# Rescheduling the first chunk: how many weight splits precede each field transpose, and when the next chunk's transposes are interleaved

A Trainium2 kernel in raw Bass, reviewed for correctness before it was run.

## The reference

~~~python
import numpy as np
import jax
import jax.numpy as jnp
def _softmax(x, axis=-1):
    return jax.nn.softmax(x, axis=axis)
def _gelu(x):
    return jax.nn.gelu(x, approximate=True)
def _silu(x):
    return jax.nn.silu(x)
def _sigmoid(x):
    return jax.nn.sigmoid(x)
def _layernorm(x, axis=-1, eps=1e-05):
    m = jnp.mean(x, axis=axis, keepdims=True)
    v = jnp.var(x, axis=axis, keepdims=True)
    return (x - m) / jnp.sqrt(v + eps)
def _scatter_add(tgt, idx, src, axis=0):
    return tgt.at[idx].add(src)
def _segment_sum(src, seg, n):
    return jax.ops.segment_sum(src, seg, n)
kernel_name = 'mk_dlrm_tower_d1_rec_r8_158832'
def setup_inputs(seed: int=0):
    np.random.seed(seed)
    _w = jnp.asarray
    def _rec_inputs():
        import jax
        import jax.numpy as jnp
        _tk = jax.random.key(seed)
        dense_ctx = jax.random.normal(jax.random.fold_in(_tk, 190), (2048, 16), jnp.float32)
        ids = jnp.stack([jax.random.randint(jax.random.fold_in(_tk, 200 + f), (2048,), 0, v, jnp.int32) for f, v in enumerate([125000, 1000, 12500, 1000, 125000, 1250, 125000, 1250, 1000, 1000, 1000, 1000, 1000, 1000, 1000, 1250, 1250, 12500, 1000, 1000, 1250, 1000, 1000, 1250, 12500, 12500, 12500, 1250, 1000, 1000, 12500, 1250, 12500, 1250, 1250, 1250, 1250, 1250, 1250, 1250])], axis=1)
        tbl_0 = 0.05 * jax.random.normal(jax.random.fold_in(_tk, 500 + 0), (125000, 64), jnp.float32)
        tbl_1 = 0.05 * jax.random.normal(jax.random.fold_in(_tk, 500 + 1), (1000, 64), jnp.float32)
        tbl_2 = 0.05 * jax.random.normal(jax.random.fold_in(_tk, 500 + 2), (12500, 64), jnp.float32)
        tbl_3 = 0.05 * jax.random.normal(jax.random.fold_in(_tk, 500 + 3), (1000, 64), jnp.float32)
        tbl_4 = 0.05 * jax.random.normal(jax.random.fold_in(_tk, 500 + 4), (125000, 64), jnp.float32)
        tbl_5 = 0.05 * jax.random.normal(jax.random.fold_in(_tk, 500 + 5), (1250, 64), jnp.float32)
        tbl_6 = 0.05 * jax.random.normal(jax.random.fold_in(_tk, 500 + 6), (125000, 64), jnp.float32)
        tbl_7 = 0.05 * jax.random.normal(jax.random.fold_in(_tk, 500 + 7), (1250, 64), jnp.float32)
        tbl_8 = 0.05 * jax.random.normal(jax.random.fold_in(_tk, 500 + 8), (1000, 64), jnp.float32)
        tbl_9 = 0.05 * jax.random.normal(jax.random.fold_in(_tk, 500 + 9), (1000, 64), jnp.float32)
        tbl_10 = 0.05 * jax.random.normal(jax.random.fold_in(_tk, 500 + 10), (1000, 64), jnp.float32)
        tbl_11 = 0.05 * jax.random.normal(jax.random.fold_in(_tk, 500 + 11), (1000, 64), jnp.float32)
        tbl_12 = 0.05 * jax.random.normal(jax.random.fold_in(_tk, 500 + 12), (1000, 64), jnp.float32)
        tbl_13 = 0.05 * jax.random.normal(jax.random.fold_in(_tk, 500 + 13), (1000, 64), jnp.float32)
        tbl_14 = 0.05 * jax.random.normal(jax.random.fold_in(_tk, 500 + 14), (1000, 64), jnp.float32)
        tbl_15 = 0.05 * jax.random.normal(jax.random.fold_in(_tk, 500 + 15), (1250, 64), jnp.float32)
        tbl_16 = 0.05 * jax.random.normal(jax.random.fold_in(_tk, 500 + 16), (1250, 64), jnp.float32)
        tbl_17 = 0.05 * jax.random.normal(jax.random.fold_in(_tk, 500 + 17), (12500, 64), jnp.float32)
        tbl_18 = 0.05 * jax.random.normal(jax.random.fold_in(_tk, 500 + 18), (1000, 64), jnp.float32)
        tbl_19 = 0.05 * jax.random.normal(jax.random.fold_in(_tk, 500 + 19), (1000, 64), jnp.float32)
        tbl_20 = 0.05 * jax.random.normal(jax.random.fold_in(_tk, 500 + 20), (1250, 64), jnp.float32)
        tbl_21 = 0.05 * jax.random.normal(jax.random.fold_in(_tk, 500 + 21), (1000, 64), jnp.float32)
        tbl_22 = 0.05 * jax.random.normal(jax.random.fold_in(_tk, 500 + 22), (1000, 64), jnp.float32)
        tbl_23 = 0.05 * jax.random.normal(jax.random.fold_in(_tk, 500 + 23), (1250, 64), jnp.float32)
        tbl_24 = 0.05 * jax.random.normal(jax.random.fold_in(_tk, 500 + 24), (12500, 64), jnp.float32)
        tbl_25 = 0.05 * jax.random.normal(jax.random.fold_in(_tk, 500 + 25), (12500, 64), jnp.float32)
        tbl_26 = 0.05 * jax.random.normal(jax.random.fold_in(_tk, 500 + 26), (12500, 64), jnp.float32)
        tbl_27 = 0.05 * jax.random.normal(jax.random.fold_in(_tk, 500 + 27), (1250, 64), jnp.float32)
        tbl_28 = 0.05 * jax.random.normal(jax.random.fold_in(_tk, 500 + 28), (1000, 64), jnp.float32)
        tbl_29 = 0.05 * jax.random.normal(jax.random.fold_in(_tk, 500 + 29), (1000, 64), jnp.float32)
        tbl_30 = 0.05 * jax.random.normal(jax.random.fold_in(_tk, 500 + 30), (12500, 64), jnp.float32)
        tbl_31 = 0.05 * jax.random.normal(jax.random.fold_in(_tk, 500 + 31), (1250, 64), jnp.float32)
        tbl_32 = 0.05 * jax.random.normal(jax.random.fold_in(_tk, 500 + 32), (12500, 64), jnp.float32)
        tbl_33 = 0.05 * jax.random.normal(jax.random.fold_in(_tk, 500 + 33), (1250, 64), jnp.float32)
        tbl_34 = 0.05 * jax.random.normal(jax.random.fold_in(_tk, 500 + 34), (1250, 64), jnp.float32)
        tbl_35 = 0.05 * jax.random.normal(jax.random.fold_in(_tk, 500 + 35), (1250, 64), jnp.float32)
        tbl_36 = 0.05 * jax.random.normal(jax.random.fold_in(_tk, 500 + 36), (1250, 64), jnp.float32)
        tbl_37 = 0.05 * jax.random.normal(jax.random.fold_in(_tk, 500 + 37), (1250, 64), jnp.float32)
        tbl_38 = 0.05 * jax.random.normal(jax.random.fold_in(_tk, 500 + 38), (1250, 64), jnp.float32)
        tbl_39 = 0.05 * jax.random.normal(jax.random.fold_in(_tk, 500 + 39), (1250, 64), jnp.float32)
        _rk = jax.random.fold_in(_tk, 7)
        W_top1 = 0.0354441 * jax.random.normal(jax.random.fold_in(_tk, 801), (796, 512), jnp.float32)
        W_top2 = 0.0441942 * jax.random.normal(jax.random.fold_in(_tk, 802), (512, 256), jnp.float32)
        W_top3 = 0.0625 * jax.random.normal(jax.random.fold_in(_tk, 803), (256, 1), jnp.float32)
        b_top1 = jnp.zeros((512,), jnp.float32)
        b_top2 = jnp.zeros((256,), jnp.float32)
        return (dense_ctx, ids, tbl_0, tbl_1, tbl_2, tbl_3, tbl_4, tbl_5, tbl_6, tbl_7, tbl_8, tbl_9, tbl_10, tbl_11, tbl_12, tbl_13, tbl_14, tbl_15, tbl_16, tbl_17, tbl_18, tbl_19, tbl_20, tbl_21, tbl_22, tbl_23, tbl_24, tbl_25, tbl_26, tbl_27, tbl_28, tbl_29, tbl_30, tbl_31, tbl_32, tbl_33, tbl_34, tbl_35, tbl_36, tbl_37, tbl_38, tbl_39, W_top1, b_top1, W_top2, b_top2, W_top3)
    dense_ctx, ids, tbl_0, tbl_1, tbl_2, tbl_3, tbl_4, tbl_5, tbl_6, tbl_7, tbl_8, tbl_9, tbl_10, tbl_11, tbl_12, tbl_13, tbl_14, tbl_15, tbl_16, tbl_17, tbl_18, tbl_19, tbl_20, tbl_21, tbl_22, tbl_23, tbl_24, tbl_25, tbl_26, tbl_27, tbl_28, tbl_29, tbl_30, tbl_31, tbl_32, tbl_33, tbl_34, tbl_35, tbl_36, tbl_37, tbl_38, tbl_39, W_top1, b_top1, W_top2, b_top2, W_top3 = _rec_inputs()
    def _L0_rec_setup():
        import jax, jax.numpy as jnp
        import numpy as np
        def _pair_indices(num_fields):
            i_idx, j_idx = np.triu_indices(num_fields, k=1)
            return (jnp.asarray(i_idx), jnp.asarray(j_idx))
        key = jax.random.key(seed)
        k1, k2 = jax.random.split(key)
        B, F, D = (256, 40, 64)
        P = F * (F - 1) // 2
        x = jax.random.normal(k1, (B, F, D), dtype=jnp.float32)
        W = jax.random.normal(k2, (P, D, D), dtype=jnp.float32) * (1.0 / np.sqrt(D))
        return {'x': x, 'W': W}
    _L0_rec_all = _L0_rec_setup()
    _L0_rec_in = {k: v for k, v in _L0_rec_all.items() if k in ('W',)}
    del _L0_rec_all
    return {'dense_ctx': dense_ctx, 'ids': ids, 'tbl_0': tbl_0, 'tbl_1': tbl_1, 'tbl_2': tbl_2, 'tbl_3': tbl_3, 'tbl_4': tbl_4, 'tbl_5': tbl_5, 'tbl_6': tbl_6, 'tbl_7': tbl_7, 'tbl_8': tbl_8, 'tbl_9': tbl_9, 'tbl_10': tbl_10, 'tbl_11': tbl_11, 'tbl_12': tbl_12, 'tbl_13': tbl_13, 'tbl_14': tbl_14, 'tbl_15': tbl_15, 'tbl_16': tbl_16, 'tbl_17': tbl_17, 'tbl_18': tbl_18, 'tbl_19': tbl_19, 'tbl_20': tbl_20, 'tbl_21': tbl_21, 'tbl_22': tbl_22, 'tbl_23': tbl_23, 'tbl_24': tbl_24, 'tbl_25': tbl_25, 'tbl_26': tbl_26, 'tbl_27': tbl_27, 'tbl_28': tbl_28, 'tbl_29': tbl_29, 'tbl_30': tbl_30, 'tbl_31': tbl_31, 'tbl_32': tbl_32, 'tbl_33': tbl_33, 'tbl_34': tbl_34, 'tbl_35': tbl_35, 'tbl_36': tbl_36, 'tbl_37': tbl_37, 'tbl_38': tbl_38, 'tbl_39': tbl_39, 'W_top1': W_top1, 'b_top1': b_top1, 'W_top2': W_top2, 'b_top2': b_top2, 'W_top3': W_top3, 'L0_rec_W': _L0_rec_in['W']}
def reference(dense_ctx, ids, tbl_0, tbl_1, tbl_2, tbl_3, tbl_4, tbl_5, tbl_6, tbl_7, tbl_8, tbl_9, tbl_10, tbl_11, tbl_12, tbl_13, tbl_14, tbl_15, tbl_16, tbl_17, tbl_18, tbl_19, tbl_20, tbl_21, tbl_22, tbl_23, tbl_24, tbl_25, tbl_26, tbl_27, tbl_28, tbl_29, tbl_30, tbl_31, tbl_32, tbl_33, tbl_34, tbl_35, tbl_36, tbl_37, tbl_38, tbl_39, W_top1, b_top1, W_top2, b_top2, W_top3, L0_rec_W):
    import jax
    import jax.numpy as jnp
    def _L0_rec_ref(x, W):
        import jax, jax.numpy as jnp
        import numpy as np
        def _pair_indices(num_fields):
            i_idx, j_idx = np.triu_indices(num_fields, k=1)
            return (jnp.asarray(i_idx), jnp.asarray(j_idx))
        B, F, D = x.shape
        i_idx, j_idx = _pair_indices(F)
        vi = x[:, i_idx, :]
        vj = x[:, j_idx, :]
        viW = jnp.einsum('bpd,pde->bpe', vi, W)
        out = jnp.einsum('bpe,bpe->bp', viW, vj)
        return out
    e = jnp.stack([tbl_0[ids[:, 0]], tbl_1[ids[:, 1]], tbl_2[ids[:, 2]], tbl_3[ids[:, 3]], tbl_4[ids[:, 4]], tbl_5[ids[:, 5]], tbl_6[ids[:, 6]], tbl_7[ids[:, 7]], tbl_8[ids[:, 8]], tbl_9[ids[:, 9]], tbl_10[ids[:, 10]], tbl_11[ids[:, 11]], tbl_12[ids[:, 12]], tbl_13[ids[:, 13]], tbl_14[ids[:, 14]], tbl_15[ids[:, 15]], tbl_16[ids[:, 16]], tbl_17[ids[:, 17]], tbl_18[ids[:, 18]], tbl_19[ids[:, 19]], tbl_20[ids[:, 20]], tbl_21[ids[:, 21]], tbl_22[ids[:, 22]], tbl_23[ids[:, 23]], tbl_24[ids[:, 24]], tbl_25[ids[:, 25]], tbl_26[ids[:, 26]], tbl_27[ids[:, 27]], tbl_28[ids[:, 28]], tbl_29[ids[:, 29]], tbl_30[ids[:, 30]], tbl_31[ids[:, 31]], tbl_32[ids[:, 32]], tbl_33[ids[:, 33]], tbl_34[ids[:, 34]], tbl_35[ids[:, 35]], tbl_36[ids[:, 36]], tbl_37[ids[:, 37]], tbl_38[ids[:, 38]], tbl_39[ids[:, 39]]], axis=1)
    z = _L0_rec_ref(e, L0_rec_W)
    z = z.reshape(z.shape[0], -1)
    h = jnp.concatenate([z, dense_ctx], axis=1)
    h = jnp.maximum(h @ W_top1 + b_top1, 0.0)
    h = jnp.maximum(h @ W_top2 + b_top2, 0.0)
    y = h @ W_top3
    return y
_drawn_inputs = setup_inputs
def setup_inputs(seed=0):
    import zlib
    import numpy as np
    out = dict(_drawn_inputs(seed))
    spreads = {'b_top1': (0.0, 0.1), 'b_top2': (0.0, 0.1)}
    factors = {}
    for name, (base, spread) in spreads.items():
        noise = np.random.default_rng([zlib.crc32(name.encode()), seed]).standard_normal(out[name].shape)
        drawn = base * np.exp(spread * noise) if base else spread * noise
        out[name] = jnp.asarray(drawn.astype(out[name].dtype))
    for name, factor in factors.items():
        out[name] = (out[name] * factor).astype(out[name].dtype)
    return out
~~~

## The kernel before

This version passed the check below.

~~~python
import concourse.bass as bass
from concourse import mybir
from contextlib import ExitStack
BATCH, FIELDS, DIM = 2048, 40, 64
PAIRS = FIELDS * (FIELDS - 1) // 2
DENSE, H1, H2 = 16, 512, 256
VOCAB = [125000, 1000, 12500, 1000, 125000, 1250, 125000, 1250, 1000, 1000, 1000, 1000, 1000, 1000, 1000,
         1250, 1250, 12500, 1000, 1000, 1250, 1000, 1000, 1250, 12500, 12500, 12500, 1250, 1000, 1000,
         12500, 1250, 12500, 1250, 1250, 1250, 1250, 1250, 1250, 1250]
P = 128
CB = 512
CHUNKS = BATCH // CB
SUB = CB // P
T = FIELDS // 2
ROW_F = 8
ROW_I = P // ROW_F
ROW_T = T - ROW_F // 2
def step_list(blocks, rows):
    steps, visits = [], []
    for lo, hi in blocks:
        ks = [2 * i + h for j in range(T // 4) for i in (j, T // 2 - 1 - j) for h in (0, 1)] if hi == T else range(hi)
        for k in ks:
            first, v = len(steps), len(visits)
            if k % 2 and k > lo:
                steps.append(("half", v, k - 1, None))
                visits[-1][2] = first
            by_row = rows and 2 * k + 1 < ROW_I
            full = [("full", v, k, t) for t in range(max(lo, k + 1), ROW_T if by_row else hi)]
            if by_row:
                apart = (len(full) - 2) // 4
                for h in (0, 1):
                    if len(steps) % 2:
                        steps.append(full.pop(0))
                    for a in (0, 1):
                        steps += [("row", v, k, (h, a))] + full[:apart]
                        full = full[apart:]
            steps += full
            visits.append([k, first, len(steps) - 1])
    return steps, visits
N = T * T // 2
ZSTEPS = 32
Z_ORDER = [0, 1, 2, 3, 6, 4, 5]
ZG = len(Z_ORDER)
ZTWO = 2
DENSE_BLOCK, DENSE_ROW = 5, 96
LASTK = DENSE_ROW + DENSE
WS = 5
WSLOTS = N // WS
WRING = 4
RAWRING = 3
WCOLS = 2 * P
HALF = WS * WCOLS // 2
SPLIT_BEFORE = [4, 7, 10, 12, 14]
XRING = 4
GRING = 4
PRING = 4
UBUF = 3
TSTEPS = T // 2
STAGE_LAG = 2
LAG = 2
M1, M2 = H1 // P, H2 // P
TOP_GROUPS = M1 + M2 + 1
W12_AT = [10, 17, 22, 26]
TOP_AT = list(range(2, 80, 5)) + list(range(80, 146, 3))
def pair(i, j):
    return i * FIELDS - i * (i + 1) // 2 + (j - i - 1)
TOPS = ([(1, m, q, q == Z_ORDER[-1]) for m in range(M1) for q in Z_ORDER] +
        [(2, m, q, q == M1 - 1) for m in range(M2) for q in range(M1)] +
        [(3, 0, q, q == M2 - 1) for q in range(M2)])
class Plan:
    def __init__(self, first, prefetch):
        self.first = first
        self.steps, self.visits = (step_list([(0, 4), (4, 8), (8, 12), (12, T)], False) if first else
                                   step_list([(0, T)], True))
        self.columns = [n for n, s in enumerate(self.steps) if s[0] != "row"]
        self.rows = [n for n, s in enumerate(self.steps) if s[0] == "row"]
        self.batches = len(self.columns) // 2
        self.groups = -(-len(self.columns) // ZSTEPS)
        self.places = []
        pair_at = None
        for n, s in enumerate(self.steps):
            if s[0] == "row" and s[3][1] == 0:
                pair_at = [n, n + 1]
                self.places.append(pair_at)
            elif s[0] == "row":
                self.places.append(pair_at)
                pair_at = None
            else:
                self.places.append([n + 1] if pair_at else [n])
        self.free_after = [max(n for n in range(N) if set(self.places[n]) & set(range(x * WS, x * WS + WS)))
                           for x in range(WSLOTS)]
        assert self.groups == (ZG if first else ZG - 1) and len(self.columns) % PRING == 0
        assert len(self.steps) == N and len(self.visits) % XRING == 0
        out = []
        tops = [] if first else list(TOPS)
        own = 0
        staged = 0 if first else 2
        split = loaded = 0
        later = []
        own_at = {21: 4, 30: 5, 43: 6, 53: 7, 63: 8, 72: 9}
        ahead = [86 + 11 * i if first else 24 + 17 * i for i in range(TSTEPS)]
        queue = [(t, e) for t in range(GRING) for e in (0, 1)] if prefetch else []
        summed = 0
        def take_later(n):
            while later and later[0][0] <= n:
                out.append(later.pop(0)[1])
        def need(t):
            nonlocal own, split, loaded
            while first and own <= t // 2:
                while own < len(SPLIT_BEFORE) and split < SPLIT_BEFORE[own]:
                    out.extend([("split", split), ("split low", split)])
                    split += 1
                    if loaded < WRING:
                        out.append(("load", loaded))
                        loaded += 1
                out.append(("transpose", 0, own))
                own += 1
        for n, (kind, v, k, t) in enumerate(self.steps):
            need(k + 1 if kind == "half" else t)
            if n in own_at:
                need(2 * own_at[n])
            take_later(n)
            more = True
            while staged <= v or more and staged < len(self.visits) and (
                    staged < XRING or self.visits[staged - XRING][2] < n) and (
                    not first or self.visits[staged][0] // 2 < own):
                more = False
                out.append(("stage", 0, staged))
                room = self.visits[staged][1] - n
                low = n + (min(STAGE_LAG, room // 3) if first else 0)
                later.append((low, ("low", 0, staged)))
                later.append((low + (min(2, room // 3) if first else min(8, room // 2)), ("spread", 0, staged)))
                staged += 1
            while later and staged > 0 and any(o[2] <= v for _, o in later if o[0] != "split low"):
                out.append(later.pop(0)[1])
            assert staged > v
            take_later(n)
            while first and split < WSLOTS and (split - 8) * WS <= n:
                out += [("split", split), ("split low", split)]
                split += 1
            while first and loaded < WSLOTS and (loaded - WRING + 1) * WS <= n:
                assert loaded < split
                out.append(("load", loaded))
                loaded += 1
            if n in TOP_AT and tops:
                out.append(("top", tops.pop(0)))
            out.append(("pairs", n))
            if prefetch and n in ahead:
                i = ahead.index(n)
                while queue and queue[0][0] <= 2 * i + 1:
                    out.append(("gather",) + queue.pop(0))
                out.append(("transpose", 1, i))
                queue += [(t, e) for t in (2 * i + GRING, 2 * i + GRING + 1) if t < T for e in (0, 1)]
            if queue and (not first and n % 4 == 0 or first and own == TSTEPS and (n % 3 == 0 or queue[0][0] < GRING)):
                out.append(("gather",) + queue.pop(0))
            if kind == "row":
                out.append(("reduce", n))
            if summed < self.batches and self.columns[2 * summed + 1] + LAG <= n:
                self.add_sum(out, summed)
                summed += 1
        assert staged == len(self.visits) and not later and not queue and not tops
        for j in range(summed, self.batches):
            self.add_sum(out, j)
        if prefetch:
            out += [("stage", 1, 0), ("low", 1, 0), ("stage", 1, 1), ("low", 1, 1), ("spread", 1, 0), ("spread", 1, 1)]
        out.append(("last z",))
        self.order = out
        uses = [o for o in out if o[0] in ("pairs", "transpose", "turn")]
        self.buffer = {o: i % UBUF for i, o in enumerate(uses)}
        self.before = {o: uses[i - UBUF] if i >= UBUF else None for i, o in enumerate(uses)}
    def add_sum(self, out, j):
        out.append(("sum", j))
        if self.rows and j + 1 == Z_ORDER.index(6) * ZSTEPS // 2:
            assert [o for o in out if o[0] == "reduce"][-1][1] == self.rows[-1]
            out.append(("turn",))
    def block(self, g):
        order = [q for q in Z_ORDER if q != 6 or not self.rows]
        return order[g]
    def z_place(self, m, h):
        g = m // ZSTEPS
        s = 2 * (m - g * ZSTEPS) + h
        ways = 3 if g == self.groups - 1 else 4
        return g, s % ways, s // ways
    def z_rows(self):
        out = []
        for m, n in enumerate(self.columns):
            kind, _, k, t = self.steps[n]
            for h in (0, 1):
                g, c, q = self.z_place(m, h)
                row = self.block(g) * P + 32 * c + 2 * q
                if kind == "half":
                    out.append((row + 1, pair(2 * (k + h), 2 * (k + h) + 1)))
                else:
                    out += [(row + e, pair(2 * k + h, 2 * t + e)) for e in (0, 1)]
        for n in self.rows:
            _, _, k, h = self.steps[n]
            i = 2 * k + h[0]
            out += [(6 * P + ROW_F * i + f, pair(i, FIELDS - ROW_F + f)) for f in range(ROW_F)]
        return out
FIRST, MIDDLE, LAST = Plan(True, True), Plan(False, True), Plan(False, False)
def slot_pieces():
    where = {(s[0],) + s[2:]: MIDDLE.places[i][0] for i, s in enumerate(MIDDLE.steps)}
    pieces = []
    for n, (kind, _, k, t) in enumerate(FIRST.steps):
        if (kind, k, t) in where:
            pieces.append((where[kind, k, t] * WCOLS, WCOLS, n * WCOLS))
        else:
            pieces += [(where["row", k, (h, 0)] * WCOLS + (t - ROW_T) * P, P, n * WCOLS + h * P) for h in (0, 1)]
    slots = [[] for _ in range(WSLOTS)]
    for at, size, source in sorted(pieces):
        slot, at = slots[at // (WS * WCOLS)], at % (WS * WCOLS)
        if slot and slot[-1][0] + slot[-1][1] == at and slot[-1][2] + slot[-1][1] == source:
            slot[-1] = (slot[-1][0], slot[-1][1] + size, slot[-1][2])
        else:
            slot.append((at, size, source))
    return slots
SLOT_PIECES = slot_pieces()
def loads_until(c, s):
    if isinstance(c, int) and c == 0:
        return s // WRING + 1
    return (WSLOTS // WRING + (c - 1) * sum(len(SLOT_PIECES[x]) for x in range(s % WRING, WSLOTS, WRING)) +
            sum(len(SLOT_PIECES[x]) for x in range(s % WRING, s + 1, WRING)))
def sums_before(c):
    if isinstance(c, int) and c == 0:
        return 0
    return FIRST.batches + (c - 1) * MIDDLE.batches
def visits_before(c):
    if isinstance(c, int) and c == 0:
        return 0
    return len(FIRST.visits) + (c - 1) * T
def pair_tower(nc, ids, tables, w_pairs, dense, w1, b1, w2, b2, w3, y):
    f32, f32r = mybir.dt.float32, mybir.dt.float32r
    i32, u32 = mybir.dt.int32, mybir.dt.uint32
    ALU = mybir.AluOpType
    ACT = mybir.ActivationFunctionType
    ctx = ExitStack()
    with ctx:
        def sb(name, shape, dt=f32):
            return ctx.enter_context(nc.sbuf_tensor(name, shape, dt))
        def sem(name):
            return ctx.enter_context(nc.semaphore(name))
        w_split = nc.dram_tensor("w_split", (P, N * WCOLS), f32, kind="Internal").ap()
        weights = sb("weights", [P, WRING, WS * WCOLS], f32r)
        staged = sb("staged", [P, XRING, 2, 2, CB], f32r)
        index_now = sb("index_now", [P, SUB * FIELDS], i32)
        gathered = sb("gathered", [P, GRING, SUB, 2 * DIM])
        emb = sb("emb", [P, 2 * T, CB])
        last_fields = sb("last_fields", [P, SUB, ROW_F * DIM])
        prod = sb("prod", [P, PRING, 2, CB])
        row_prod = sb("row_prod", [P, 2, ROW_F * DIM])
        row_sums = sb("row_sums", [P, SUB, P])
        z = sb("z", [P, ZG + ZTWO, CB])
        top_space = sb("top_space", [P, (M1 + 1) * CB + 2 * ZG * P])
        h1 = top_space[:, 0:M1 * CB].rearrange("p (m n) -> p m n", m=M1)
        ysb = top_space[0:1, M1 * CB:(M1 + 1) * CB]
        w12s = top_space[:, (M1 + 1) * CB:].rearrange("p (b q n) -> p b q n", b=2, q=ZG)
        raw = top_space[:, 0:RAWRING * HALF].rearrange("p (r n) -> p r n", r=RAWRING)
        high = top_space[:, RAWRING * HALF:2 * RAWRING * HALF].rearrange("p (r n) -> p r n", r=RAWRING)
        h2 = z[:, 3:3 + M2, :]
        w3s = sb("w3s", [P, M2])
        b1s = sb("b1s", [P, M1])
        b2s = sb("b2s", [P, M2])
        ident = sb("ident", [P, P])
        band = sb("band", [P, 62])
        u = ctx.enter_context(nc.psum_tensor("u", [P, UBUF, 2, CB], f32))
        zacc = ctx.enter_context(nc.psum_tensor("zacc", [P, CB], f32))
        tacc = ctx.enter_context(nc.psum_tensor("tacc", [P, CB], f32))
        index_loaded = sem("index_loaded")
        small_loaded = sem("small_loaded")
        w12_loaded = [sem(f"w12_loaded{i}") for i in (0, 1)]
        dense_loaded = sem("dense_loaded")
        ident_made = sem("ident_made")
        band_made = sem("band_made")
        raw_loaded = [sem(f"raw_loaded{i}") for i in range(RAWRING)]
        high_ready = sem("high_ready")
        split_ready = sem("split_ready")
        w_stored = [sem(f"w_stored{i}") for i in range(RAWRING)]
        w_loaded = [sem(f"w_loaded{i}") for i in range(WRING)]
        rows_gathered = [sem(f"rows_gathered{i}") for i in range(GRING)]
        rows_transposed = sem("rows_transposed")
        emb_ready = sem("emb_ready")
        last_kept = sem("last_kept")
        rows_reduced = sem("rows_reduced")
        rows_turned = sem("rows_turned")
        x_high = sem("x_high")
        x_low_first = sem("x_low_first")
        x_low_rest = sem("x_low_rest")
        staged_ready = sem("staged_ready")
        u_ready = sem("u_ready")
        prod_ready = sem("prod_ready")
        sums_done = sem("sums_done")
        z_copied = sem("z_copied")
        top_ready = sem("top_ready")
        top_copied = sem("top_copied")
        out_stored = sem("out_stored")
        block = ctx.enter_context(nc.Block())
        def emb_base(c, ahead):
            if isinstance(c, int):
                return (c + ahead) % 2 * T
            return (c - 1) * T if ahead else (2 - c) * T
        def z_block(c, ago, q):
            if q >= ZTWO:
                return z[:, q, :]
            if isinstance(c, int):
                return z[:, q + ZG * ((c - ago) % 2), :]
            place = (c - 1) * ZG + q if ago else (2 - c) * ZG + q
            return z[:, bass.ds(place, 1), :].rearrange("p o n -> p (o n)")
        def top_group(item):
            layer, m, _, _ = item
            return {1: 0, 2: M1, 3: M1 + M2}[layer] + m
        def last_accumulator(item):
            return (tacc[:, :], u[:, 0, 0, :], u[:, 0, 1, :])[top_group(item) % 3]
        def alone(engine, c):
            if not isinstance(c, int):
                engine.nop(nofuse=True)
        def chunks(engine, body):
            body(0, FIRST)
            with engine.Fori(1, CHUNKS - 1) as c:
                body(c, MIDDLE)
            body(CHUNKS - 1, LAST)
        def low_parts(engine, c, ahead, v, plan):
            k = MIDDLE.visits[v][0] if ahead else plan.visits[v][0]
            engine.wait_ge(x_high, visits_before(c + ahead) + v + 1)
            alone(engine, c)
            for e in (0, 1):
                own = slice(e * DIM, (e + 1) * DIM)
                x = emb[own, bass.ds(emb_base(c, ahead) + k, 1), :].rearrange("p o n -> p (o n)")
                ins = engine.tensor_tensor(staged[own, v % XRING, e, 1, :], x,
                                           staged[own, v % XRING, e, 0, :].bitcast(f32), ALU.subtract)
            ins.then_inc(x_low_first if plan is FIRST and not ahead else x_low_rest, 1)
        def split_low(engine, s):
            engine.wait_ge(high_ready, s + 1)
            engine.tensor_tensor(raw[:, s % RAWRING, :], raw[:, s % RAWRING, :], high[:, s % RAWRING, :],
                                 ALU.subtract).then_inc(split_ready, 1)
        @block.sync
        def _(sp):
            def load_raw(s):
                if s >= RAWRING:
                    sp.wait_ge(w_stored[s % RAWRING], (s // RAWRING) * 32)
                sp.dma_start(raw[:, s % RAWRING, :], w_pairs[:, s * HALF:(s + 1) * HALF]
                             ).then_inc(raw_loaded[s % RAWRING], 16)
            for s in range(RAWRING):
                load_raw(s)
            sp.dma_start(w3s[:, :], w3).then_inc(small_loaded, 16)
            sp.dma_start(b1s[:, :], b1).then_inc(small_loaded, 16)
            sp.dma_start(b2s[:, :], b2).then_inc(small_loaded, 16)
            for o in FIRST.order:
                if o[0] == "split low":
                    s = o[1]
                    sp.wait_ge(split_ready, s + 1)
                    for part, rows in ((high, slice(0, DIM)), (raw, slice(DIM, P))):
                        sp.dma_start(w_split[rows, s * 2 * HALF:(s + 1) * 2 * HALF].rearrange("p (h n) -> h p n", h=2),
                                     part[:, s % RAWRING, :]).then_inc(w_stored[s % RAWRING], 16)
                    if 1 <= s < WSLOTS - RAWRING + 1:
                        load_raw(s - 1 + RAWRING)
                elif o[0] == "load":
                    s = o[1]
                    sp.wait_ge(w_stored[s % RAWRING], (s // RAWRING + 1) * 32)
                    if s >= WRING:
                        sp.wait_ge(u_ready, (s - WRING + 1) * WS)
                    sp.dma_start(weights[:, s % WRING, :].bitcast(f32),
                                 w_split[:, s * WS * WCOLS:(s + 1) * WS * WCOLS]).then_inc(w_loaded[s % WRING], 16)
            def load_w12(image, b):
                if b < M1:
                    sp.dma_start(w12s[:, b % 2, :, :],
                                 w1[:, bass.ds(image, 1), b, :, :].rearrange("p o q n -> p (o q) n")
                                 ).then_inc(w12_loaded[b % 2], 16)
                else:
                    sp.dma_start(w12s[:, b % 2, 0:M1, :], w2[:, b - M1, :, :]).then_inc(w12_loaded[b % 2], 16)
            def body(c, plan):
                if plan is FIRST:
                    return
                image = 1 if plan is LAST else c - 1
                for s in range(WSLOTS):
                    if s < WRING:
                        sp.wait_ge(u_ready, (c - 1) * N + MIDDLE.free_after[s - WRING] + 1)
                    else:
                        sp.wait_ge(u_ready, c * N + plan.free_after[s - WRING] + 1)
                    if s < 2:
                        load_w12(image, s)
                    for at, size, source in SLOT_PIECES[s]:
                        sp.dma_start(weights[:, s % WRING, at:at + size].bitcast(f32),
                                     w_split[:, source:source + size]).then_inc(w_loaded[s % WRING], 16)
                    if s in W12_AT:
                        b = 2 + W12_AT.index(s)
                        sp.wait_ge(top_ready, (c - 1) * TOP_GROUPS + b - 1)
                        load_w12(image, b)
            chunks(sp, body)
            for b in range(M1 + M2):
                sp.wait_ge(top_ready, (CHUNKS - 1) * TOP_GROUPS + b - 1 if b > 1 else
                           (CHUNKS - 2) * TOP_GROUPS + M1 + M2 + b - 1)
                load_w12(1, b)
        @block.gpsimd
        def _(pool):
            pool.memset(ident[:, :], 0.0).then_inc(ident_made, 1)
            pool.wait_ge(ident_made, 1)
            pool.affine_select(out=ident[:, :], in_=ident[:, :], compare_op=ALU.not_equal, fill=1.0, base=0,
                               pattern=[[-1, P]], channel_multiplier=1).then_inc(ident_made, 1)
            def load_index(c):
                if not (isinstance(c, int) and c == 0):
                    for i in range(GRING):
                        pool.wait_ge(rows_gathered[i], c * (T // GRING * 2 * SUB * 16))
                alone(pool, c)
                pool.dma_start(index_now[:, :], ids[:, bass.ds(c * SUB * FIELDS, SUB * FIELDS)]
                               ).then_inc(index_loaded, 16)
                pool.wait_ge(index_loaded, (c + 1) * 16)
            def gather(c, t, e):
                if not (isinstance(c, int) and c == 0 and t < GRING):
                    pool.wait_ge(rows_transposed, c * TSTEPS + (t - GRING) // 2 + 1)
                    if t < GRING and not (isinstance(c, int) and c == 1):
                        pool.wait_ge(last_kept, 2 * (c - 1))
                pool.nop(nofuse=True)
                for s in range(SUB):
                    col = s * FIELDS + 2 * t + e
                    pool.indirect_dma_start(
                        out=gathered[:, t % GRING, s, e * DIM:(e + 1) * DIM], out_offset=None,
                        in_=tables[2 * t + e],
                        in_offset=bass.IndirectOffsetOnAxis(ap=index_now[:, col:col + 1].bitcast(u32), axis=0),
                    ).then_inc(rows_gathered[t % GRING], 16)
            load_index(0)
            for t in range(T):
                for e in (0, 1):
                    gather(0, t, e)
            def gathers_landed(c, t, e):
                for tt, halves in ((t, e + 1), (t - 1, 2)):
                    if tt >= 0:
                        pool.wait_ge(rows_gathered[tt % GRING],
                                     (c * (T // GRING) + tt // GRING) * (2 * SUB * 16) + halves * SUB * 16)
            def body(c, plan):
                gathered_last = (c, T - 1, 1)
                for o in plan.order:
                    if o[0] == "gather":
                        if o[1:] == (0, 0):
                            load_index(c + 1)
                        gather(c + 1, o[1], o[2])
                        gathered_last = (c + 1, o[1], o[2])
                    elif o[0] == "low" and not (plan is FIRST and o[1] == 0):
                        if gathered_last:
                            gathers_landed(*gathered_last)
                        low_parts(pool, c, o[1], o[2], plan)
                        pool.wait_ge(x_low_rest, (c + o[1] - 1) * T + o[2] + 1)
                        gathered_last = None
            chunks(pool, body)
        def slot_is_new(c, v):
            return isinstance(c, int) and c == 0 and v < XRING
        def staged_slot_free(engine, c, v, plan):
            if v >= XRING:
                engine.wait_ge(u_ready, c * N + plan.visits[v - XRING][2] + 1)
            elif not slot_is_new(c, v):
                engine.wait_ge(u_ready, (c - 1) * N + last_use(v) + 1)
        def last_use(v):
            return max(p.visits[len(p.visits) - XRING + v][2] for p in (FIRST, MIDDLE))
        @block.scalar
        def _(act):
            def copy_emb(c, ahead, i, plan):
                act.wait_ge(rows_transposed, (c + ahead) * TSTEPS + i + 1)
                if not (isinstance(c, int) and c + ahead < 2):
                    act.wait_ge(prod_ready, (c + ahead - 1) * N)
                alone(act, c)
                nc.scalar.activation(emb[:, bass.ds(emb_base(c, ahead) + 2 * i, 2), :],
                                     u[:, plan.buffer["transpose", ahead, i], :, :], ACT.Copy).then_inc(emb_ready, 1)
                if ahead and 2 * i >= ROW_T:
                    if not (isinstance(c, int) and c == 0):
                        act.wait_ge(prod_ready, c * N + plan.rows[-1] + 1)
                    for h in (0, 1):
                        t = 2 * i + h
                        ins = nc.scalar.activation(last_fields[:, :, (t - ROW_T) * P:(t - ROW_T + 1) * P],
                                                   gathered[:, t % GRING, :, :], ACT.Copy)
                    ins.then_inc(last_kept, 1)
            def stage(c, ahead, v, plan):
                k = MIDDLE.visits[v][0] if ahead else plan.visits[v][0]
                act.wait_ge(emb_ready, (c + ahead) * TSTEPS + k // 2 + 1)
                staged_slot_free(act, c + ahead, v, plan)
                alone(act, c)
                for e in (0, 1):
                    x = emb[e * DIM:(e + 1) * DIM, bass.ds(emb_base(c, ahead) + k, 1), :].rearrange("p o n -> p (o n)")
                    for half in (0, 1):
                        ins = nc.scalar.activation(staged[half * DIM:(half + 1) * DIM, v % XRING, e, 0, :], x,
                                                   ACT.Copy)
                ins.then_inc(x_high, 1)
            def spread(c, ahead, v):
                if isinstance(c, int) and c + ahead == 0:
                    act.wait_ge(x_low_first, v + 1)
                else:
                    act.wait_ge(x_low_rest, (c + ahead - 1) * T + v + 1)
                for e in (0, 1):
                    low = staged[:, v % XRING, e, 1, :]
                    ins = nc.scalar.activation(low[(1 - e) * DIM:(2 - e) * DIM, :],
                                               low[e * DIM:(e + 1) * DIM, :].bitcast(f32), ACT.Copy)
                ins.then_inc(staged_ready, 1)
            def split_high(s):
                act.wait_ge(raw_loaded[s % RAWRING], (s // RAWRING + 1) * 16)
                nc.scalar.activation(high[:, s % RAWRING, :].bitcast(f32r), raw[:, s % RAWRING, :], ACT.Copy
                                     ).then_inc(high_ready, 1)
            def copy_z(c, g, plan):
                act.wait_ge(sums_done, sums_before(c) + min((g + 1) * ZSTEPS // 2, plan.batches))
                if not (isinstance(c, int) and c == 0):
                    if g == ZTWO:
                        act.wait_ge(top_ready, (c - 1) * TOP_GROUPS + M1)
                    elif g == ZTWO + 1:
                        act.wait_ge(top_ready, c * TOP_GROUPS)
                    alone(act, c)
                q = plan.block(g)
                rows = DENSE_ROW if q == DENSE_BLOCK else P
                nc.scalar.activation(z_block(c, 0, q)[0:rows, :], zacc[0:rows, :], ACT.Copy).then_inc(z_copied, 1)
                if g == ZTWO:
                    act.dma_start(z[DENSE_ROW:LASTK, DENSE_BLOCK, :],
                                  dense[:, bass.ds(c * CB, CB)]).then_inc(dense_loaded, 16)
            def copy_top(c, item, tacc):
                layer, m, _, _ = item
                act.wait_ge(top_ready, c * TOP_GROUPS + top_group(item) + 1)
                if layer == 1:
                    ins = nc.scalar.activation(h1[:, m, :], tacc[:, :], ACT.Relu, bias=b1s[:, m:m + 1])
                elif layer == 2:
                    ins = nc.scalar.activation(h2[:, m, :], tacc[:, :], ACT.Relu, bias=b2s[:, m:m + 1])
                else:
                    ins = nc.scalar.activation(ysb, tacc[0:1, :], ACT.Copy)
                ins.then_inc(top_copied, 1)
                if layer == 3:
                    act.wait_ge(top_copied, (c + 1) * TOP_GROUPS)
                    act.dma_start(y[:, bass.ds(c * CB, CB)], ysb).then_inc(out_stored, 16)
                    act.wait_ge(out_stored, (c + 1) * 16)
            def body(c, plan):
                for o in plan.order:
                    if o[0] == "transpose":
                        copy_emb(c, o[1], o[2], plan)
                    elif o[0] == "stage":
                        stage(c, o[1], o[2], plan)
                    elif o[0] == "spread":
                        spread(c, o[1], o[2])
                    elif o[0] == "split":
                        split_high(o[1])
                    elif o[0] == "sum" and (o[1] + 1) * 2 % ZSTEPS == 0:
                        copy_z(c, (o[1] + 1) * 2 // ZSTEPS - 1, plan)
                    elif o[0] == "turn":
                        act.wait_ge(rows_turned, c)
                        nc.scalar.activation(z[:, 6, :], u[:, plan.buffer[o], 0, :], ACT.Copy).then_inc(z_copied, 1)
                    elif o[0] == "last z":
                        copy_z(c, plan.groups - 1, plan)
                    elif o[0] == "top" and o[1][3]:
                        copy_top(c - 1, o[1], tacc)
            act.wait_ge(small_loaded, 3 * 16)
            chunks(act, body)
            for item in TOPS:
                if item[3]:
                    copy_top(CHUNKS - 1, item, last_accumulator(item))
        @block.vector
        def _(dve):
            dve.memset(band[:, :], 0.0).then_inc(band_made, 1)
            dve.wait_ge(band_made, 1)
            dve.memset(band[0:DIM, 30:31], 1.0).then_inc(band_made, 1)
            dve.memset(band[DIM:P, 31:32], 1.0).then_inc(band_made, 1)
            def multiply(c, n, plan):
                kind, _, k, t = plan.steps[n]
                if plan is FIRST:
                    dve.wait_ge(emb_ready, (k + 1 if kind == "half" else t) // 2 + 1)
                elif n == 0:
                    dve.wait_ge(emb_ready, (c + 1) * TSTEPS)
                    dve.wait_ge(last_kept, 2 * c)
                dve.wait_ge(u_ready, c * N + n + 1)
                products = u[:, plan.buffer["pairs", n], :, :]
                if kind == "row":
                    j = plan.rows.index(n)
                    if j:
                        dve.wait_ge(rows_reduced, (c - 1) * 2 * ROW_I + j)
                    a = t[1]
                    nc.vector.tensor_tensor(row_prod[:, :, :], products, last_fields[:, 2 * a:2 * a + 2, :],
                                            ALU.mult).then_inc(prod_ready, 1)
                    return
                m = plan.columns.index(n)
                if not (isinstance(c, int) and c == 0 and m < PRING):
                    dve.wait_ge(sums_done, sums_before(c) + (m - PRING) // 2 + 1)
                alone(dve, c)
                if kind == "half":
                    x = emb[:, bass.ds(emb_base(c, 0) + k, 2), :]
                else:
                    x = emb[:, bass.ds(emb_base(c, 0) + t, 1), :].broadcast_to([P, 2, CB])
                nc.vector.tensor_tensor(prod[:, m % PRING, :, :], products, x, ALU.mult).then_inc(prod_ready, 1)
            def reduce_rows(c, n, plan):
                dve.wait_ge(prod_ready, c * N + n + 1)
                _, _, k, (h, a) = plan.steps[n]
                q = ROW_F * (2 * k + h)
                nc.vector.tensor_reduce(row_sums[:, 2 * a:2 * a + 2, q:q + ROW_F],
                                        row_prod[:, :, :].rearrange("p s (f e) -> p s f e", f=ROW_F),
                                        axis=mybir.AxisListType.X, op=ALU.add).then_inc(rows_reduced, 1)
            def body(c, plan):
                for o in plan.order:
                    if o[0] == "low" and plan is FIRST and o[1] == 0:
                        low_parts(dve, c, o[1], o[2], plan)
                    elif o[0] == "split low":
                        split_low(dve, o[1])
                    elif o[0] == "pairs":
                        multiply(c, o[1], plan)
                    elif o[0] == "reduce":
                        reduce_rows(c, o[1], plan)
            chunks(dve, body)
        @block.tensor
        def _(pe):
            def transpose_step(c, ahead, i, b):
                for h in (0, 1):
                    t = 2 * i + h
                    turns = (c + ahead) * (T // GRING) + t // GRING + 1
                    pe.wait_ge(rows_gathered[t % GRING], turns * (2 * SUB * 16))
                    for s in range(SUB):
                        last = nc.tensor.transpose(u[:, b, h, s * P:(s + 1) * P],
                                                   gathered[:, t % GRING, s, :], ident[:, :])
                last.then_inc(rows_transposed, 1)
            def pair_step(c, n, plan):
                kind, v, k, t = plan.steps[n]
                place = plan.places[n][0]
                for s in sorted({x // WS for x in plan.places[n]}):
                    if n and s <= max(x // WS for y in plan.places[:n] for x in y):
                        continue
                    pe.wait_ge(w_loaded[s % WRING], loads_until(c, s) * 16)
                if n == plan.visits[v][1] or n == 0:
                    pe.wait_ge(staged_ready, visits_before(c) + v + 1)
                w0 = place % (WRING * WS) * WCOLS
                w = weights[:, :, :].rearrange("p r n -> p (r n)")[:, w0:w0 + len(plan.places[n]) * WCOLS]
                out = u[:, plan.buffer["pairs", n], :, :]
                if kind == "row":
                    h, a = t
                    x = staged[:, v % XRING, h, :, :]
                    for b in (0, 1):
                        for part in (0, 1):
                            last = nc.tensor.matmul(out[:, b, :], x[:, part, (2 * a + b) * P:(2 * a + b + 1) * P], w,
                                                    start=(part == 0), stop=(part == 1))
                else:
                    for h in (0, 1):
                        x = staged[:, v % XRING, h, :, :] if kind == "full" else staged[:, (v - 1 + h) % XRING, 0, :, :]
                        for part in (0, 1):
                            last = nc.tensor.matmul(out[:, h, :], w[:, h * P:(h + 1) * P], x[:, part, :],
                                                    start=(part == 0), stop=(part == 1))
                last.then_inc(u_ready, 1)
            def sum_step(c, j, plan):
                pe.wait_ge(prod_ready, c * N + plan.columns[2 * j + 1] + 1)
                if j % (ZSTEPS // 2) == 0 and not (isinstance(c, int) and c == 0 and j == 0):
                    g = j // (ZSTEPS // 2)
                    pe.wait_ge(z_copied, c * ZG + (Z_ORDER.index(plan.block(g - 1)) + 1 if g else 0))
                tiles = [plan.z_place(m, h)[:2] for m in range(len(plan.columns)) for h in (0, 1)]
                for m in (2 * j, 2 * j + 1):
                    for h in (0, 1):
                        g, cg, q = plan.z_place(m, h)
                        last = nc.tensor.matmul(zacc[32 * cg:32 * cg + 32, :], band[:, 30 - 2 * q:62 - 2 * q],
                                                prod[:, m % PRING, h, :], start=(q == 0),
                                                stop=(g, cg) not in tiles[2 * m + h + 1:])
                last.then_inc(sums_done, 1)
            def turn_rows(c, b):
                pe.wait_ge(rows_reduced, c * 2 * ROW_I)
                for s in range(SUB):
                    last = nc.tensor.transpose(u[:, b, 0, s * P:(s + 1) * P], row_sums[:, s, :], ident[:, :])
                last.then_inc(rows_turned, 1)
            def top_step(now, ago, item, tacc):
                c = now - ago
                layer, m, q, end = item
                if q == 0:
                    group = top_group(item)
                    if ago:
                        if isinstance(c, int) and c > 0 or group:
                            pe.wait_ge(top_copied, c * TOP_GROUPS + group)
                    elif group == 0:
                        pe.wait_ge(top_copied, c * TOP_GROUPS)
                        pe.wait_ge(prod_ready, CHUNKS * N)
                    elif layer == 1:
                        if group == 3:
                            pe.wait_ge(top_copied, c * TOP_GROUPS + 1)
                    elif m == 0:
                        pe.wait_ge(top_copied, c * TOP_GROUPS + group)
                if layer < 3 and q == 0:
                    b = m if layer == 1 else M1 + m
                    pe.wait_ge(w12_loaded[b % 2], ((M1 + M2) // 2 * c + b // 2 + 1) * 16)
                if layer == 1 and m == 0:
                    pe.wait_ge(z_copied, c * ZG + Z_ORDER.index(q) + 1)
                    if q == DENSE_BLOCK:
                        pe.wait_ge(dense_loaded, (c + 1) * 16)
                if layer == 1:
                    rows = LASTK if q == DENSE_BLOCK else P
                    last = nc.tensor.matmul(tacc[:, :], w12s[0:rows, m % 2, q, :], z_block(now, ago, q)[0:rows, :],
                                            start=(q == 0), stop=end)
                elif layer == 2:
                    last = nc.tensor.matmul(tacc[:, :], w12s[:, (M1 + m) % 2, q, :], h1[:, q, :],
                                            start=(q == 0), stop=end)
                else:
                    last = nc.tensor.matmul(tacc[0:1, :], w3s[:, q:q + 1], h2[:, q, :], start=(q == 0), stop=end)
                if end:
                    last.then_inc(top_ready, 1)
            pe.wait_ge(ident_made, 2)
            pe.wait_ge(band_made, 3)
            pe.wait_ge(small_loaded, 3 * 16)
            def body(c, plan):
                begun = False
                for o in plan.order:
                    if o[0] in ("pairs", "transpose", "turn"):
                        if not begun and plan is not FIRST:
                            pe.wait_ge(emb_ready, (c + 1) * TSTEPS)
                            pe.wait_ge(prod_ready, c * N)
                            pe.wait_ge(z_copied, c * ZG - 1)
                        begun = True
                        if plan.before[o]:
                            if plan.before[o][0] == "pairs":
                                pe.wait_ge(prod_ready, c * N + plan.before[o][1] + 1)
                            elif plan.before[o][0] == "turn":
                                pe.wait_ge(z_copied, c * ZG + Z_ORDER.index(6) + 1)
                            else:
                                pe.wait_ge(emb_ready, (c + plan.before[o][1]) * TSTEPS + plan.before[o][2] + 1)
                    if o[0] == "pairs":
                        pair_step(c, o[1], plan)
                    elif o[0] == "transpose":
                        transpose_step(c, o[1], o[2], plan.buffer[o])
                    elif o[0] == "sum":
                        sum_step(c, o[1], plan)
                    elif o[0] == "turn":
                        turn_rows(c, plan.buffer[o])
                    elif o[0] == "top":
                        top_step(c, 1, o[1], tacc)
            chunks(pe, body)
            for item in TOPS:
                top_step(CHUNKS - 1, 0, item, last_accumulator(item))
def kernel(**inputs):
    import numpy as np
    import concourse.bacc as bacc
    from concourse.bass_utils import run_bass_kernel_spmd
    nc = bacc.Bacc("TRN2", target_bir_lowering=False, num_devices=1)
    arrays = {}
    def given(name, a):
        a = np.ascontiguousarray(a)
        arrays[name] = a
        return nc.dram_tensor(name, a.shape, mybir.dt.from_np(a.dtype), kind="ExternalInput").ap()
    ids = np.asarray(inputs["ids"])
    ids = given("ids", ids.reshape(CHUNKS * SUB, P, FIELDS).transpose(1, 0, 2).reshape(P, -1))
    tables = [given(f"tbl_{f}", np.asarray(inputs[f"tbl_{f}"])) for f in range(FIELDS)]
    w = np.asarray(inputs["L0_rec_W"])
    w_pairs = np.zeros((DIM, N, 2, P), w.dtype)
    for n, (kind, _, k, t) in enumerate(FIRST.steps):
        for h in (0, 1):
            if kind == "half":
                w_pairs[:, n, h, DIM:] = w[pair(2 * (k + h), 2 * (k + h) + 1)]
            else:
                for e in (0, 1):
                    w_pairs[:, n, h, e * DIM:(e + 1) * DIM] = w[pair(2 * k + h, 2 * t + e)]
    w_pairs = given("w_pairs", w_pairs.reshape(DIM, WSLOTS, 2, HALF).transpose(2, 0, 1, 3).reshape(P, -1))
    top1 = np.asarray(inputs["W_top1"])
    w1 = np.zeros((2, ZG * P, H1), top1.dtype)
    for image, plan in enumerate((FIRST, MIDDLE)):
        for row, p in plan.z_rows():
            w1[image, row] = top1[p]
        w1[image, DENSE_BLOCK * P + DENSE_ROW:DENSE_BLOCK * P + LASTK] = top1[PAIRS:]
    w1 = given("w_top1", w1.reshape(2, ZG, P, M1, P).transpose(2, 0, 3, 1, 4))
    w2 = given("w_top2", np.asarray(inputs["W_top2"]).reshape(M1, P, M2, P).transpose(1, 2, 0, 3))
    w3 = given("w_top3", np.asarray(inputs["W_top3"]).reshape(M2, P).T)
    b1 = given("b_top1", np.asarray(inputs["b_top1"]).reshape(M1, P).T)
    b2 = given("b_top2", np.asarray(inputs["b_top2"]).reshape(M2, P).T)
    dense = given("dense", np.asarray(inputs["dense_ctx"]).T)
    y = nc.dram_tensor("y", (BATCH, 1), mybir.dt.float32, kind="ExternalOutput").ap()
    pair_tower(nc, ids, tables, w_pairs, dense, w1, b1, w2, b2, w3, y.rearrange("b o -> o b"))
    r = run_bass_kernel_spmd(nc, [arrays], core_ids=[0])
    return r.results[0]["y"]
~~~

## The change

The first chunk has to split the pair weights into high and low parts, transpose its own embeddings and prefetch those of the next chunk. The new `SPLIT_BEFORE` asks for more weight splitting ahead of each early transpose, so that the stores of `w_split` run further ahead of the pair matmuls. The new `ahead` list starts the next chunk's transposes at step 68 instead of 86 and spaces them 13 steps apart instead of 11, which spreads gathers, transposes and copies more evenly over the chunk.

~~~diff
--- before.py
+++ after.py
@@ -49,9 +49,9 @@
 WRING = 4
 RAWRING = 3
 WCOLS = 2 * P
 HALF = WS * WCOLS // 2
-SPLIT_BEFORE = [4, 7, 10, 12, 14]
+SPLIT_BEFORE = [5, 9, 13, 17, 19]
 XRING = 4
 GRING = 4
 PRING = 4
 UBUF = 3
@@ -97,9 +97,9 @@
         staged = 0 if first else 2
         split = loaded = 0
         later = []
         own_at = {21: 4, 30: 5, 43: 6, 53: 7, 63: 8, 72: 9}
-        ahead = [86 + 11 * i if first else 24 + 17 * i for i in range(TSTEPS)]
+        ahead = [68 + 13 * i if first else 24 + 17 * i for i in range(TSTEPS)]
         queue = [(t, e) for t in range(GRING) for e in (0, 1)] if prefetch else []
         summed = 0
         def take_later(n):
             while later and later[0][0] <= n:
~~~

## The check

The check is the build for the chip, then a run in the instruction-level simulator with its race detector on. The run must end, and the outputs must be finite and agree with the reference within bounds. The ways it can end:

A. it passes
B. a data race: two accesses to the same memory (SBUF, PSUM or DRAM) that nothing orders, a PSUM bank conflict among them
C. a semaphore race: a wait that different increments can meet, or an increment or clear that is not ordered with a wait and can change what the wait sees
D. deadlock or hang: instructions wait on each other for ever, whether the build finds the cycle, the simulator stops, or the run times out
E. NaN or inf turns up in an output or on the way
F. wrong values: finite, but they differ from the reference by more than the check allows
G. a read of memory that was never written or still holds another tile's data, or an access out of bounds
H. the build refuses the kernel: no space, an operand or instruction that the hardware rules do not allow, or a check of the builder such as low-precision accumulation
I. the chip stops the program with an error

## The review, before the run

**Step numbers of FIRST.** The blocks (0,4), (4,8), (8,12) and (12,20) give steps 0-7, 8-31, 32-71 and 72-199, with 44 visits. These do not depend on the change, so the size asserts, `places`, `SLOT_PIECES` and `z_rows` stay as they were.

**Weight splits.** `need` now emits splits 0-4 before own transpose 0, and the rate rule brings the count to 9 at n=0 and 10 at n=5. Splits 10-12 come at n=8, 13-16 at n=10, 17-18 at n=21, and the rate rule resumes at n=55.
- `load_raw(s)` waits for both stores of s-3 on `w_stored`, so neither `raw` nor `high` is overwritten in flight.
- SP's order stays feasible. Raw 12 is loaded after store 10, which sits behind load 4, and load 4 needs only `u_ready` >= 5. Raw 17 and 18 follow stores 15 and 16, both ahead of load 5.
- `assert loaded < split` holds. Safe.

**Gather queue.** At n=68 the loop pops gathers for t=0,1. The rest drain on every third step from n=72, with t=2,3 on consecutive steps, and (19,1) goes out at n=171. The queue is empty before the end, so the final assert holds. `load_index(1)` still waits for all four `rows_gathered` to reach 640 before it rewrites `index_now`. Safe.

**Order of transposes: the least trusted place.** Two counters identify a transpose by its number: `rows_transposed`, on which the pool's slot wait also waits, and `emb_ready`. Both assume that chunk 0's ten transposes come before any of chunk 1's.

Own transposes 4 to 9 are emitted by `own_at = {21: 4, 30: 5, 43: 6, 53: 7, 63: 8, 72: 9}`. Steps 64-71 need no t above 11, so `own` is 9 from n=63 until n=72. The old first `ahead` entry was 86, after 72. The new one is 68.

The uses of `u` therefore run: pairs 68, transpose (1,0), pairs 69, 70, 71, transpose (0,9), pairs 72.

Following the counts:
- Pool: gathers (1,0,·) and (1,1,·) wait for `rows_transposed` >= 10 - 2 + 1 = 9. Own transposes 0-8 satisfy this, so the rows land.
- PE: transpose (1,0) finds `rows_gathered` at 768 in slots 0 and 1, runs, and raises `rows_transposed` from 9 to 10.
- ACT: `copy_emb(0, 1, 0)` executes `act.wait_ge(rows_transposed, (c + ahead) * TSTEPS + i + 1)`, which is 11. The value is 10. The next increment is transpose (0,9), still to come on PE.
- PE: with `UBUF = 3`, pairs 71 reuses the buffer of transpose (1,0). It executes `pe.wait_ge(emb_ready, (c + plan.before[o][1]) * TSTEPS + plan.before[o][2] + 1)`, again 11. ACT has made nine copies, so `emb_ready` is 9.

PE cannot reach transpose (0,9) without `emb_ready` 11. ACT, in order, cannot make another copy without `rows_transposed` 11. Only PE increments the one and only ACT the other. If pairs 69 or 70 lacked a staged operand, PE would stop earlier for the same reason. DVE, SP and Pool then wait behind these two.

**Second fault behind the first.** Gathers for t=2,3 of chunk 1 wait for `rows_transposed` >= 10, which should mean own transpose 9 has read slots 2 and 3. Transpose (1,0) now supplies that 10, so Pool may overwrite fields 18-19 before they are read. PE never reaches the read, so the conflicting pair never runs. The overwrite is ordered after the earlier slot readers, because the PE increment that releases it follows them. A data race before the stop is unlikely.

**Semaphore races.** All `rows_transposed` increments come from PE in program order, so no unordered increments compete for one wait.

**Other chunks and numerics.** MIDDLE and LAST are unchanged, and so are the arithmetic, dtypes and initialisation.

A 1%, B 4%, C 1%, D 91%, E 0%, F 1%, G 1%, H 1%, I 0%

Forecast: D

## The result

The version deadlocked.

~~~text
DeadlockException: Deadlock detected!
simulate(): machine quiescent with 9 timeline(s) still parked — deadlock:
  core 0 I-1543: parked on SemWait { wait: SyncWait { sync_type: semaphore, id: 123, ant_name: Some("rows_transposed"), wait_mode: sem_ge_imm, wait_value: Some(11), wait_reg: None }, receive_overhead_ns: 8 }
  core 0 I-214: parked on SemWait { wait: SyncWait { sync_type: semaphore, id: 111, ant_name: Some("split_ready"), wait_mode: sem_ge_imm, wait_value: Some(23), wait_reg: None }, receive_overhead_ns: 0 }
  core 0 I-3531: parked on SemWait { wait: SyncWait { sync_type: semaphore, id: 123, ant_name: Some("rows_transposed"), wait_mode: sem_ge_imm, wait_value: Some(11), wait_reg: None }, receive_overhead_ns: 8 }
  core 0 I-3533: parked on DeviceAcquire { device: Engine { engine: Activation, component: WAIT_STAGE }, role: OTHER, parts: DeviceParts { mask: 65535, mode: 0 } }
  core 0 I-3534: parked on DeviceAcquire { device: Engine { engine: Activation, component: WAIT_STAGE }, role: OTHER, parts: DeviceParts { mask: 65535, mode: 0 } }
  core 0 I-3536: parked on DeviceAcquire { device: Engine { engine: Activation, component: WAIT_STAGE }, role: OTHER, parts: DeviceParts { mask: 65535, mode: 0 } }
  core 0 I-5235: parked on SemWait { wait: SyncWait { sync_type: semaphore, id: 110, ant_name: Some("high_ready"), wait_mode: sem_ge_imm, wait_value: Some(23), wait_reg: None }, receive_overhead_ns: 7 }
  core 0 I-5238: parked on DeviceAcquire { device: Engine { engine: DVE, component: WAIT_STAGE }, role: OTHER, parts: DeviceParts { mask: 65535, mode: 0 } }
  core 0 I-8840: parked on SemWait { wait: SyncWait { sync_type: semaphore, id: 124, ant_name: Some("emb_ready"), wait_mode: sem_ge_imm, wait_value: Some(11), wait_reg: None }, receive_overhead_ns: 12 }
  Core 0: ACT waits for PE, PE waits for ACT.
  The program has branches, so an instruction said to be still to come may never run.
  Core 0: ACT is stuck at I-3531 (Activation, kernel.py:460): rows_transposed (Sem123) is 10 and must be >= 11. PE I-8860 (Matmult, kernel.py:605) would add 1, but comes 17 instructions after I-8840, where PE is stuck; 19 more instructions would add to it.
  Core 0: PE is stuck at I-8840 (EventSemaphore, just before kernel.py:631): emb_ready (Sem124) is 9 and must be >= 11. ACT I-3531 (Activation, kernel.py:460) would add 1, but ACT is stuck at it; 20 more instructions would add to it.
[cut]
~~~

## Why

**The fault.** The line `ahead = [68 + 13 * i if first else 24 + 17 * i for i in range(TSTEPS)]` puts the first transpose of chunk 1 before the last transpose of chunk 0. That last one stays where `own_at = {21: 4, 30: 5, 43: 6, 53: 7, 63: 8, 72: 9}` puts it: before step 72. Steps 64 to 71 need no t above 11, so nothing pulls it forward. The old first entry, 86, came after 72.

**Order on `u`.** FIRST now gives: pairs 68, transpose (1,0), pairs 69, 70, 71, transpose (0,9), pairs 72. PE and ACT both walk `plan.order`. On ACT, therefore, the copy for (1,0) stands before the copy for (0,9).

**Counters.** The waits take a transpose's number to be its place in execution: `(c + ahead) * TSTEPS + i + 1`. For (1,0) that is 11, although it runs tenth.

- PE runs own transposes 0 to 8, then (1,0). `rows_transposed` is 10.
- ACT has made nine copies. It reaches the copy for (1,0), needs 11 and stops. `emb_ready` stays at 9. The report says "rows_transposed (Sem123) is 10 and must be >= 11".
- PE goes on to pairs 71. With `UBUF = 3` this takes over the buffer of (1,0) and waits for `emb_ready` 11. The report says "emb_ready (Sem124) is 9 and must be >= 11".

The eleventh increment of `rows_transposed` is transpose (0,9), which stands on PE after pairs 71. The report places that increment 17 instructions after the PE stop. ACT waits for PE to reach it, and PE waits for ACT's copies.

**The other parked waits.**

- DVE at `high_ready` 23 and SP at `split_ready` 23 both want split 22. The rate rule emits it at n=70, so it is queued on ACT behind the blocked copy.
- I-1543, at `rows_transposed` 11, must be Pool, since only Pool and ACT wait on that semaphore and ACT's stop is I-3531. In FIRST, the value 11 on Pool belongs to the chunk 1 gathers of t=4 or 5. Pool has thus already passed t=2 and 3, which wait for 10.
- The gathers of t=2 and 3 reuse slots 2 and 3, whose t=18 and 19 (fields 36 to 39) own transpose 9 has not yet read. This is a second effect of the same reordering, hidden by the stop.

**Repair.** None is shown. A small one is to start `ahead` for the first chunk at 72 or later, with every entry still below 200, for example `72 + 13 * i`, whose last entry is 189. The `need` call at step 72 comes before its `pairs`, and an ahead transpose comes after, so all ten own transposes would come first. The counts would then mean what the waits assume. The early gathers would be cured too, since 10 would again include own transpose 9. Not run. Restoring `86 + 11 * i` has the same effect on this order and is also not run together with the new `SPLIT_BEFORE`.

**Unrelated lines.** The `SPLIT_BEFORE` change does not move either transpose in this crossing. SP and DVE parked at split 22, so the earlier splits went through in this run.

**Not settled.** The run does not show whether the rest of the new split schedule, or an `ahead` spacing of 13 with a later start, passes to the end and gives right values.

## On a chip

Yes: the cycle is made of the kernel's own semaphore waits on PE and ACT, so both engines would stall for ever and the execute would time out. This rests on the code and on the Trainium skill's page "Debugging Trainium Hangs", which lists unsatisfiable semaphore waits as a cause of kernel hangs.

## The review in hindsight

The review forecast D and named the cycle that the tool reported, with the same values: `rows_transposed` 10 against 11 and `emb_ready` 9 against 11.

The deciding step was to put the new first entry of `ahead`, 68, next to the entry `72: 9` of `own_at`. Writing out the uses of `u` from pairs 68 to pairs 72 then showed transpose (1,0) running tenth while its consumers waited for an eleventh. Following `UBUF = 3` three uses further gave the PE wait at pairs 71, which closed the cycle.

The review left open whether pairs 69 or 70 would stop PE sooner for lack of a staged operand. The report settles that: PE got as far as the wait for 11.

Its second finding, that the gathers for t=2 and 3 are released early, fits the parked wait I-1543. Its remark that DVE and SP would queue up behind the cycle fits their waits for 23. One slip is a name: its "fields 18-19" are the blocks t=18 and 19, which hold fields 36 to 39.

## What to carry to other kernels

When a schedule is retimed, list every counter whose wait value is computed from an item's number, and check that the items still run in the order of those numbers. Two streams that share one counter, such as this chunk's and the next chunk's transposes, must not cross unless the wait values change with them. The same crossing can also release a slot too early, so every consumer of the counter needs checking, not only the first one that blocks.
